# A change to a kernel

A Trainium2 kernel in raw Bass. Each change is traced through the code before it is run; then its result is given, and at the end why.

## The inputs

From the reference program:

~~~python
kernel_name = 'mk_flamingo_gated_d2_seqx_r4_ec4d10'
~~~

The reference program's inputs, by name, type and shape:

~~~text
x: float32 [4, 1024, 256]
ctx_1024: float32 [4, 77, 256]
mask_BxSxS2_bk0: bool [4, 1024, 77]
mask_1x1xSxS2_bk0: bool [1, 1, 1024, 77]
g_xattn: float32 [2]
g_ffn: float32 [2]
L0_xattn_Wq: float32 [256, 256]
L0_xattn_Wk: float32 [256, 256]
L0_xattn_Wv: float32 [256, 256]
L0_ffn_A: float32 [6, 100, 16]
L0_ffn_B: float32 [6, 16, 256]
L0_ffn_w_gate: float32 [256, 6]
L0_ffn_wt_w: float32 [256, 256]
L0_ffn_wt_b: float32 [256]
L0_ffn_wd_w: float32 [256, 256]
L0_ffn_wd_b: float32 [256]
L0_ffn_scale: float32 [1]
L1_xattn_Wv: float32 [16, 16]
L1_xattn_Wk: float32 [16, 16]
L1_xattn_Wq: float32 [16, 16]
L1_xattn_Wo: float32 [256, 256]
L1_xattn_bo: float32 [256]
L1_ffn_g_info: float32 [12, 2, 256]
L1_ffn_W_qkv: float32 [256, 768]
L1_ffn_W_proj: float32 [256, 256]
L1_ffn_b_proj: float32 [256]
~~~

## The kernel

This version passes the check below. Parts that the changes do not touch are left out, as marked.

~~~python
from contextlib import ExitStack
import numpy as np
import concourse.bass as bass
from concourse import mybir
F32 = mybir.dt.float32
BF16 = mybir.dt.bfloat16
U8 = mybir.dt.uint8
ALU = mybir.AluOpType
ACT = mybir.ActivationFunctionType
AX = mybir.AxisListType.X
B, S, C = 4, 1024, 256
KX = 77
H, D = 16, 16
E, L, R = 6, 100, 16
REG = 5
P = 128
T = B * S
NT = T // P
NC = T // 512
TB = S // P
# ... lines 21 to 27 left out
def build_program(nc, ins, out):
    ctx = ExitStack()
    with ctx:
# ... lines 31 to 34 left out
        X = sb("X", [P, NT, C])
# ... lines 36 to 39 left out
        XNT = R1[:, :].rearrange("p (j t) -> p j t", j=2)
        XN = sb("XN", [P, 2, 4, C])
        stats = sb("stats", [P, NT, 6])
        mv = sb("mv", [P, NT, 2])
        rstd = sb("rstd", [P, NT])
        mhalf = sb("mhalf", [P, NT])
        identF = sb("identF", [P, P])
        identB = sb("identB", [P, P], BF16)
        gates = sb("gates", [P, 4])
        small = sb("small", [P, 544])
        ps = ctx.enter_context(nc.psum_tensor("ps", [P, 4096], F32))
        def bank(i, n=1):
            return ps[:, 512 * i:512 * (i + n)]
# ... lines 53 to 70 left out
        ballg, wtT, wdT = wa(0, 204, 2), wa(204, 512, 2), wa(716, 512, 2)
        ballT, wg = ballg[:, :, 0:96], ballg[:, :, 96:102]
        AT, A1x = wa(1228, 100), wa(1328, 98)
        BW = sb("BW", [P, C])
        BWt = sb("BWt", [P, 2, 97])
# ... lines 76 to 89 left out
        s_gt = sem("gates_tanh")
        s_ks = sem("setup_product")
        s_ksc = sem("setup_copied")
        s_st = sem("stats_done")
        s_ag = sem("aggregated")
        s_rs = sem("rstd_done")
        s_xn = sem("chunk_normalised")
        s_tr = sem("chunk_transposed")
        s_xt = sem("chunk_transpose_copied")
# ... lines 99 to 115 left out
        s_e0 = sem("probs0")
# ... lines 117 to 119 left out
        s_x1 = sem("x1_added")
        NB16 = E * R
# ... lines 122 to 125 left out
        yg = R2f[0:NB16 + E, 0:4096]
# ... lines 127 to 139 left out
        s_wf = sem("ffn0_weights_loaded")
        s_fc = sem("ffn0_constants")
        s_xg = sem("gated_ln_added")
        s_gl = sem("gate_logits")
# ... lines 144 to 146 left out
        s_y = sem("y_product")
        s_yc = sem("y_copied")
# ... lines 149 to 404 left out
        USERS = [("score", n) for n in range(4 * SHIFT)]
# ... lines 406 to 421 left out
        def ln_chunk_buf(c):
            return XN[:, c % 2]
        @block.sync
        def _(sp):
            def load_x(b):
                sp.dma_start(X[:, TB * b:TB * b + TB, :],
# ... lines 428 to 438 left out
            sp.dma_start(wg, ins["w_gate"].rearrange("(j p) n -> p j n", p=P)).then_inc(s_wf, 16)
            sp.dma_start(ballT, ins["ballT"].rearrange("(j p) n -> p j n", p=P)).then_inc(s_wf, 16)
            sp.dma_start(wtT, ins["wtT"].rearrange("(j p) n -> p j n", p=P)).then_inc(s_wf, 16)
            sp.dma_start(wdT, ins["wdT"].rearrange("(j p) n -> p j n", p=P)).then_inc(s_wf, 16)
            sp.dma_start(AT[0:NB16, :], ins["AT"]).then_inc(s_wf, 16)
            sp.wait_ge(s_fc, 2)
            sp.dma_start(A1x[1:L, 0:NB16], ins["A1"][1:L, :]).then_inc(s_wf, 16)
            sp.dma_start(BWt[:, :, 96], ins["wt_b"].rearrange("(j p) -> p j", p=P),
                         allow_slow_non_contiguous=True).then_inc(s_wf, 16)
            sp.dma_start(BW[97:98, :], ins["wd_b"].rearrange("(a n) -> a n", a=1)).then_inc(s_wf, 16)
            sp.dma_start(fscale, ins["scale"].rearrange("(a n) -> a n", a=1).to_broadcast([P, 1])).then_inc(s_wf, 16)
            sp.dma_start(wo1[:, :, :], ins["wo1T"].rearrange("(j p) n -> p j n", p=P)).then_inc(s_w1, 16)
            sp.dma_start(wproj[:, :, :], ins["wproj"].rearrange("(j p) n -> p j n", p=P)).then_inc(s_w1, 16)
            sp.dma_start(bo1[:, :], ins["bo1"].rearrange("(a n) -> a n", a=1).to_broadcast([P, C])).then_inc(s_w1, 16)
            sp.dma_start(bp2[:, :], ins["bproj"].rearrange("(a n) -> a n", a=1).to_broadcast([P, C])).then_inc(s_w1, 16)
# ... lines 454 to 499 left out
            def write_qk(dst, c, filled, written):
                rows = slice(C * (c // 2), C * (c // 2) + C)
# ... lines 502 to 555 left out
            for k in (2, 0, 1, 3):
                for b in range(B):
                    row = TB * (B * k + b)
                    sp.dma_start(CR[k, b].rearrange("g (i n) -> i g n", n=P),
                                 clsT[row:row + TB].unsqueeze(1).to_broadcast([TB, 4, P])
# ... lines 561 to 609 left out
            def store_out(c):
                sp.wait_ge(s_x3, NC + c + 1)
                sp.dma_start(out[c // 2].rearrange("(i p) c -> p i c", p=P)[:, 4 * (c % 2):4 * (c % 2) + 4, :],
                             X[:, 4 * c:4 * c + 4, :]).then_inc(s_out, 16)
# ... lines 614 to 649 left out
        def _(pool):
            pool.memset(identF[:, :], 0.0).then_inc(s_const, 1)
# ... lines 652 to 655 left out
            pool.affine_select(out=identF[:, :], in_=identF[:, :], compare_op=ALU.not_equal, fill=1.0,
                               base=0, pattern=[[-1, P]], channel_multiplier=1).then_inc(s_const, 1)
            pool.wait_ge(s_const, 5)
            pool.tensor_copy(identB[:, :], identF[:, :]).then_inc(s_const, 1)
# ... lines 660 to 662 left out
            pool.affine_select(out=blk[:, :], in_=blk[:, :], compare_op=ALU.is_ge, fill=0.0,
                               base=15, pattern=[[16, 8]], channel_multiplier=-1).then_inc(s_const, 1)
            def ln_rstd(k, batches=range(B)):
                for b in batches:
                    v = slice(TB * b, TB * b + TB)
                    pool.wait_ge(s_ag, B * k + b + 1)
                    pool.tensor_scalar(rstd[:, v], mv[:, v, 1], LN_EPS, None, ALU.add).then_inc(s_rs, 1)
                    pool.wait_ge(s_rs, 2 * (B * k + b) + 1)
                    pool.tensor_tensor(rstd[:, v], rstd[:, v], mhalf[:, v], ALU.pow).then_inc(s_rs, 1)
            ln_rstd(0)
            pool.memset(A1x[0:L, :], 1.0).then_inc(s_fc, 1)
            pool.wait_ge(s_fc, 1)
# ... lines 675 to 681 stand in the diff
            pool.memset(tiny, TINY).then_inc(s_v1m, 1)
            pool.wait_ge(s_y, NC)
            pool.wait_ge(s_ks, 9)
            pool.memset(V1a, 0.0).then_inc(s_v1m, 1)
            pool.wait_ge(s_v1m, 2)
            pool.memset(V1a[:, :, :, D:D + 1], 1.0).then_inc(s_v1m, 1)
            for c in range(NC):
                v = slice(4 * c, 4 * c + 4)
                pool.wait_ge(s_ar, c + 1)
                pool.tensor_tensor(attn[:, v, :], attn[:, v, :], arec[:, v, :].to_broadcast([P, 4, L]),
                                   ALU.mult).then_inc(s_an, 1)
            pool.wait_ge(s_u, NC)
# ... lines 694 to 701 left out
            pool.wait_ge(s_gt, 1)
            pool.tensor_scalar(bo1[:, :], bo1[:, :], gates[:, 1:2], None, ALU.mult).then_inc(s_gb, 1)
# ... lines 704 to 723 left out
            ln_rstd(2, [0])
# ... lines 725 to 727 left out
            ln_rstd(2, [1])
# ... lines 729 to 735 left out
            ln_rstd(2, [2])
            pool.wait_ge(s_rs, 2 * (2 * B + 3))
            for m in range(2 * UNITS):
# ... lines 739 to 742 left out
                if m == 4:
                    ln_rstd(2, [3])
                    pool.wait_ge(s_rs, 2 * 3 * B)
                if m in (20, 23, 26, 29):
                    b = (m - 20) // 3
                    pool.wait_ge(s_xn, NC * 2 + 2 * b + 2)
                    xs = X[:, TB * b:TB * b + TB, :]
                    pool.tensor_tensor(xs, xs, bo1[:, :].unsqueeze(1).to_broadcast([P, TB, C]), ALU.add).then_inc(s_xb, 1)
# ... lines 751 to 761 left out
            for b in range(B):
                pool.memset(regm[0:REG, TB * b:TB * b + 1], 1.0).then_inc(s_c2, 1)
# ... lines 764 to 766 left out
            pool.tensor_scalar(bp2[:, :], bp2[:, :], gates[:, 3:4], None, ALU.mult).then_inc(s_gb, 1)
            ln_rstd(3, range(B - 1))
            for c in range(NC):
                pool.wait_ge(s_qm, c + 1)
                pool.tensor_tensor(PB2[:, c % 2, 2], resQ[:, c % 2], PB2[:, c % 2, 1], ALU.subtract).then_inc(s_ql, 1)
                if c == 1:
                    ln_rstd(3, [B - 1])
# ... lines 774 to 795 left out
            pool.wait_ge(s_xn, 4 * NC)
            for b in range(B):
                xs = X[:, TB * b:TB * b + TB, :]
                pool.tensor_tensor(xs, xs, bp2[:, :].unsqueeze(1).to_broadcast([P, TB, C]), ALU.add).then_inc(s_xb, 1)
            def divide_out(k, half):
# ... lines 801 to 803 left out
                pool.tensor_tensor(o, o, Den2[half], ALU.mult).then_inc(s_nd2, 1)
# ... lines 805 to 808 left out
                if u + 2 < UNITS:
                    pool.wait_ge(s_pv2, 2 + 16 * (u + 1))
                    stage_values(u + 2, u % 2)
            for half in range(2):
                divide_out(UNITS // 2 - 1, half)
        @block.scalar
        def _(act):
            for n, (dst, i, rows, cols) in enumerate(
                    [(kT0[:, j, :], 4 + j, P, 308) for j in range(2)]
                    + [(KW0[:, j, :], 6 + j, P, 308) for j in range(2)]):
                act.wait_ge(s_ks, n + 1)
                act.copy(dst, bank(i)[0:rows, 0:cols]).then_inc(s_ksc, 1)
# ... lines 821 to 828 stand in the diff
                    then(c)
            def probs0(b):
                act.wait_ge(s_nb0, 3 * b + 3)
                act.activation(P0[:, b, :], bank(4 + 2 * (b % 2), 2)[0:KX, :], ACT.Exp, bias=nb0[:, b:b + 1],
                               scale=1.0 / 16, accum_out=den0[:, b:b + 1]).then_inc(s_e0, 1)
            def beside_copies(c):
                if c == 1:
                    act.wait_ge(s_g, 32)
                    act.activation(gates[:, :], graw, ACT.Tanh).then_inc(s_gt, 1)
                    act.preload_act_table_set("natural_log_exp_and_others")
# ... lines 839 to 855 stand in the diff
            act.wait_ge(s_k1, 2)
            act.copy(kpart[:, 0], bank(2, 2).rearrange("p (j n) -> p j n", j=2)[:, :, 0:308]).then_inc(s_k1c, 1)
            for c in range(NC):
                act.wait_ge(s_ot, c + 1)
                act.copy(OHT[:, 512 * c:512 * c + 512], bank(4 + c % 2)[0:98, :]).then_inc(s_otc, 1)
            for c in range(NC):
                act.wait_ge(s_am, c + 1)
                for i in range(4):
                    ex = act.activation(attn[:, 4 * c + i, :], bank(4 + c % 2)[:, L * i:L * i + L], ACT.Exp,
                                        bias=amx[:, 4 * c + i, :])
                ex.then_inc(s_ae, 1)
            for c in range(NC):
                act.wait_ge(s_at, c + 1)
                act.copy(aT[:, 512 * c:512 * c + 512], bank(6 + c % 2)[0:L, :]).then_inc(s_atc, 1)
# ... lines 870 to 883 left out
            def part_h(n, src):
# ... lines 885 to 890 left out
                act.copy(parts_of(c)[:, 0, n % 2], src).then_inc(s_ph, 1)
            def part_m(n):
                act.wait_ge(s_pr, half_place(n) + 1)
                act.copy(parts_of(n // 2)[:, 1, n % 2], xres[:, n // 2 % 2, n % 2]).then_inc(s_pm, 1)
# ... lines 895 to 912 left out
            for j in range(2):
                act.copy(V1a[:, :, 8 * j:8 * j + 8, 0:D],
# ... lines 915 to 920 left out
            def stage_rows1(m):
# ... lines 922 to 924 left out
                act.copy(mrow1[:, m % 2], bank(2)[SR:SR1, :]).then_inc(s_mrs, 1)
            def copy_out1(m):
# ... lines 927 to 929 left out
                act.copy(Oe[:, m % 2], bank(7)).then_inc(s_oc, 1)
# ... lines 931 to 949 left out
            for c in range(NC):
# ... lines 951 to 953 left out
                act.copy(OnT[:, c % 2], bank(2 * (c % 2), 2).rearrange("p (j t) -> p j t", j=2)).then_inc(s_onc, 1)
            def transpose_copy(c):
                act.wait_ge(s_tr, NC * 4 + c + 1)
                act.copy(XNT3[:, :, 512 * c:512 * c + 512],
                         bank(4, 2).rearrange("p (j t) -> p j t", j=2)).then_inc(s_xt, 1)
            def copy_sums(c):
# ... lines 960 to 962 left out
                act.copy(sums, bank(0)).then_inc(s_smc, 1)
            transpose_copy(0)
            for c in range(NC):
# ... lines 966 to 971 left out
                act.copy(PB2[:, c % 2, 0], q).then_inc(s_qh, 1)
# ... lines 973 to 979 left out
                act.copy(PB2[:, c % 2, 1], resQ[:, c % 2]).then_inc(s_qm, 1)
            for c in range(NC):
# ... lines 982 to 986 left out
                act.copy(PB2[:, c % 2, 0], k_pair(c).rearrange("p (j t) -> p j t", j=2)).then_inc(s_kh, 1)
# ... lines 988 to 990 left out
                act.copy(PB2[:, c % 2, 1], resK).then_inc(s_km, 1)
# ... lines 992 to 995 left out
            for b in range(B):
# ... lines 997 to 1004 left out
                act.copy(PnT, bank(6, 2).rearrange("p (k n) -> p k n", k=TB)).then_inc(s_rpc, 1)
# ... lines 1006 to 1015 left out
            def copy_out2(u, half):
# ... lines 1017 to 1019 left out
                act.copy(Oe2[:, half, :], bank(7)).then_inc(s_oe2, 1)
# ... lines 1021 to 1037 left out
        def _(pe):
# ... lines 1039 to 1043 left out
            for j in range(2):
# ... lines 1045 to 1047 left out
                mm.then_inc(s_ks, 1)
            pe.wait_ge(s_ksc, 2)
            for j in range(2):
# ... lines 1051 to 1053 left out
                mm.then_inc(s_ks, 1)
            for n in range(2):
                for b in (2 * n, 2 * n + 1):
                    for i in range(2):
                        mm = pe.matmul(bank(4 + n)[0:KX, C * (b % 2):C * (b % 2) + C],
                                       ctxT[:, i, KX * b:KX * b + KX], wv0[:, i, :],
                                       start=(i == 0 and b % 2 == 0), stop=(i == 1), skip_group_check=True)
                mm.then_inc(s_ks, 1)
            def ln_transposes(k, then=lambda c: None, chunks=range(NC)):
                pe.wait_ge(s_const, 8)
                for c in chunks:
                    pe.wait_ge(s_xn, NC * k + c + 1)
                    if NC * k + c >= 2:
                        pe.wait_ge(s_xt, NC * k + c - 1)
                    for j in range(2):
                        for i in range(4):
                            mm = pe.transpose(bank(2 * (c % 2) + j)[:, P * i:P * i + P],
                                              ln_chunk_buf(c)[:, i, P * j:P * j + P], identF[:, :])
                    mm.then_inc(s_tr, 1)
                    then(c)
            def scores0(b):
                pe.wait_ge(s_xt, 2 * b + 2)
                if b < 2:
                    pe.wait_ge(s_ksc, 6)
                else:
                    pe.wait_ge(s_e0, b - 1)
                for q in range(2):
                    for i in range(2):
                        mm = pe.matmul(bank(4 + 2 * (b % 2) + q)[0:KX, :], KW0[:, i, KX * b:KX * b + KX],
# ... lines 1083 to 1088 stand in the diff
                    pe.wait_ge(s_xt, 6)
                if b == 1:
                    scores0(2)
                    pe.wait_ge(s_x1, 4)
                    ln_transposes(0, chunks=range(6, NC))
# ... lines 1094 to 1143 stand in the diff
            pe.wait_ge(s_bd, 3)
            pe.wait_ge(s_xt, 2 * NC)
            for j in range(2):
                mm = pe.matmul(bank(j)[:, 0:308], bd[:, 1, :], ctxT[:, j, :], start=True, stop=True)
            mm.then_inc(s_k1, 1)
            pe.wait_ge(s_k1c, 1)
            for j in range(2):
                mm = pe.matmul(bank(2 + j)[:, 0:308], bd[:, 2, :], k1T[:, j, :], start=True, stop=True)
            mm.then_inc(s_k1, 1)
            pe.wait_ge(s_gc, 7)
            for c in range(NC):
                if c >= 2:
# ... lines 1156 to 1161 left out
            def token_products(c, i, first):
                t = 512 * c + P * i
                o = bank(2 * (c % 2) + i // 2)[:, C * (i % 2):C * (i % 2) + C]
                if first:
                    for j in range(2):
                        pe.matmul(o, XNT[:, j, t:t + P], wdT[:, j, :], start=(i % 2 == 0 and j == 0), stop=False,
                                  skip_group_check=True)
                    return
                mm = pe.matmul(o, usel[:, t:t + P], BW[0:98, :], start=(c >= 2 and i % 2 == 0), stop=(c < 2),
                               skip_group_check=True)
                if c >= 2:
                    for j in range(2):
                        mm = pe.matmul(o, XNT[:, j, t:t + P], wdT[:, j, :], start=False, stop=(j == 1),
                                       skip_group_check=True)
                return mm
            pe.wait_ge(s_fc, 3 + E)
            for c in range(NC):
# ... lines 1179 to 1181 left out
                for i in range(4):
                    t = 512 * c + P * i
                    mm = pe.matmul(bank(4 + c % 2)[:, L * i:L * i + L], ysel[:, t:t + P], AT[0:NB16, :],
                                   start=(i == 0), stop=True, skip_group_check=True)
# ... lines 1186 to 1189 left out
            for c in range(NC):
# ... lines 1191 to 1193 left out
                for i in range(4):
                    mm = pe.transpose(bank(6 + c % 2)[0:L, P * i:P * i + P], attn[:, 4 * c + i, :], identF[:, :])
# ... lines 1196 to 1204 left out
            def transpose_half(n, dst):
                pe.wait_ge(s_xn, NC * 2 + n // 2 + 1)
                for i in range(4):
                    mm = pe.transpose(dst[:, P * i:P * i + P],
                                      ln_chunk_buf(n // 2)[:, i, P * (n % 2):P * (n % 2) + P], identF[:, :])
# ... lines 1210 to 1223 left out
            for j in range(2):
                for b in range(B):
                    mm = pe.matmul(bank(j)[0:KX, P * b:P * b + P], ctxT[:, j, KX * b:KX * b + KX], bd[:, 0, :],
                                   start=(b == 0), stop=True, skip_group_check=True)
# ... lines 1228 to 1240 left out
            def max_product1(u, qs):
                b, hg = u // 4, u % 4
                pe.wait_ge(s_xs[u % 3], 16 * STACK_DMAS * (u // 3 + 1))
                for q in qs:
# ... lines 1245 to 1248 left out
                    pe.matmul(o, mb1[:, P * q:P * q + P], I4, start=True, stop=False, skip_group_check=True)
                    for j in range(4):
                        mm = pe.matmul(o[:, KX * j:KX * j + KX], Xs[u % 3][0:SR, j, P * q:P * q + P],
                                       K1s[0:SR, 4 * hg + j, KX * b:KX * b + KX], start=False, stop=True,
                                       skip_group_check=True)
# ... lines 1254 to 1290 left out
            def out_transposes1(m):
# ... lines 1292 to 1294 left out
                for i in range(4):
                    mm = pe.transpose(bank(3)[:, P * i:P * i + P], Oe[:, m % 2, P * i:P * i + P], identF[:, :])
# ... lines 1297 to 1313 left out
            def transposes1(c):
                if c >= 2:
                    pe.wait_ge(s_onc, c - 1)
                for j in range(2):
                    for i in range(4):
                        mm = pe.transpose(bank(2 * (c % 2) + j)[:, P * i:P * i + P],
                                          On[:, 4 * c + i, P * j:P * j + P], identF[:, :])
# ... lines 1321 to 1325 left out
            for c in range(NC):
# ... lines 1327 to 1333 left out
                for i in range(4):
                    o = bank(4 + 2 * (c % 2) + i // 2)[:, C * (i % 2):C * (i % 2) + C]
                    for j in range(2):
                        mm = pe.matmul(o, OnT[:, c % 2, j, P * i:P * i + P], wo1[:, j, :],
                                       start=(i % 2 == 0 and j == 0), stop=(j == 1), skip_group_check=True)
                mm.then_inc(s_wo, 1)
            def transposes3(c):
                pe.wait_ge(s_xn, NC * 3 + c + 1)
                if c == 0:
                    pe.wait_ge(s_x3, NC - 1)
                else:
                    pe.wait_ge(s_xt, NC * 2 + c)
                for j in range(2):
                    for i in range(4):
                        mm = pe.transpose(bank(4 + j)[:, P * i:P * i + P],
                                          ln_chunk_buf(c)[:, i, P * j:P * j + P], identF[:, :])
# ... lines 1350 to 1361 left out
            def sim_transposes(c):
# ... lines 1363 to 1365 left out
                for i in range(4):
                    mm = pe.transpose(bank(1)[:, P * i:P * i + P], sums[:, P * i:P * i + P], identF[:, :])
                mm.then_inc(s_smt, 1)
            def projection(o, kind, c):
                for j in range(2):
                    for i in range(2):
                        mm = pe.matmul(o[:, 512 * j:512 * j + 512],
                                       wqkv[:, i, C * kind + P * j:C * kind + P * j + P],
                                       XNT3[:, i, 512 * c:512 * c + 512], start=(i == 0), stop=(i == 1))
                mm.then_inc(s_qp, 1)
            def value_projection(c):
                for i in range(4):
                    for j in range(2):
                        mm = pe.matmul(bank(6 + i // 2)[:, C * (i % 2):C * (i % 2) + C],
                                       XNT3[:, j, 512 * c + P * i:512 * c + P * i + P], wqkv[:, j, 2 * C:3 * C],
                                       start=(i % 2 == 0 and j == 0), stop=(j == 1), skip_group_check=True)
# ... lines 1382 to 1393 left out
            def register_transposes(b):
# ... lines 1395 to 1399 left out
                for k in range(TB):
                    mm = pe.transpose(bank(6 + k // 4)[:, P * (k % 4):P * (k % 4) + P], Pn[:, P * k:P * k + P],
                                      identF[:, :])
                mm.then_inc(s_rpt, 1)
            def register_values(b):
                pe.wait_ge(s_rpc, b + 1)
                for k in range(TB):
                    for j in range(2):
                        mm = pe.matmul(bank(6)[64 * j:64 * j + 64, 0:P], PnT[:, k, 64 * j:64 * j + 64],
                                       V2[:, 4 * b + 2 * j:4 * b + 2 * j + 2, k, :],
                                       start=(k == 0), stop=(k == TB - 1))
# ... lines 1411 to 1420 left out
            for c in range(NC):
                if c + 1 < NC:
                    transposes3(c + 1)
                pe.wait_ge(s_xt, NC * 2 + c + 1)
# ... lines 1425 to 1433 left out
            for c in range(NC):
                if c >= 2:
                    pe.wait_ge(s_krs, c - 1)
                else:
                    pe.wait_ge(s_xt, NC * 3)
# ... lines 1439 to 1454 left out
                if c == 3:
                    pe.wait_ge(s_sc2, 9)
                    pe.transpose(bank(0)[0:2, 0:P], mm2, identF[:, :]).then_inc(s_cp, 1)
# ... lines 1458 to 1460 left out
                if c == 5:
                    pe.wait_ge(s_sc2, CLS_DONE - 1)
                    pe.transpose(bank(0)[:, 0:P], cls.rearrange("p k i -> p (k i)"), identF[:, :]).then_inc(s_cp, 1)
# ... lines 1464 to 1468 left out
            def take_third(what, n):
                place = PLACE[what, n]
                if place >= 3:
                    before, i = USERS[place - 3]
                    pe.wait_ge(s_sfree if before == "score" else s_bfree, i + 1)
# ... lines 1474 to 1482 left out
            def max_rows(o, half):
                pe.transpose(o[0:16, 0:P], MX[:, half].rearrange("p j q -> p (j q)"), identF[:, :]).then_inc(s_turn, 1)
            def values2(u, s, j):
# ... lines 1486 to 1489 left out
                for h in range(4):
                    mm = pe.matmul(bank(7)[32 * h:32 * h + 32, :], VST[j][:, k, h, :], PR[:, s % 2, h, :],
                                   start=(k == 0), stop=(k == TB - 1))
# ... lines 1493 to 1540 left out
            def project2(i):
# ... lines 1542 to 1552 left out
                o = bank(2 * (c % 2) + q // 2)[:, C * (q % 2):C * (q % 2) + C]
                for j in range(2):
                    mm = pe.matmul(o, OT2[:, j, c // 2, 512 * (c % 2) + P * q:512 * (c % 2) + P * q + P],
                                   wproj[:, j, :], start=(q % 2 == 0 and j == 0), stop=(j == 1),
                                   skip_group_check=True)
# ... lines 1558 to 1583 left out
            pe.wait_ge(s_row[0], 16)
            pe.wait_ge(s_rgn, B)
            for i in range(4 * SHIFT):
                scores2(0, i // 4, i % 4, 0)
                if i < LEAD:
                    max_tile(n + i, 32 - LEAD + i, 0)
            pe.wait_ge(s_vst, 1)
            for s in range(SHIFT - 1):
                values2(0, s, 0)
            for u in range(UNITS):
                body_pe(u, u % 2, (u + 1) // 2 + 1, last=u + 1 == UNITS)
            for i in range(14, NT):
# ... lines 1596 to 1612 stand in the diff
                    if NC * k + c >= 2:
                        before = (0, NC, 2 * NC, 4 * NC)[k]
                        halves = 4 if c in (2, 3) else 2 * (c - 1)
                        dve.wait_ge(s_tr, before + (halves if k == 2 and c >= 2 else c - 1))
                    if k == 1 and c >= 2:
                        dve.wait_ge(s_xg, c - 1)
                    for i in range(4):
                        ins_ = dve.tensor_scalar(ln_chunk_buf(c)[:, i, :], X[:, 4 * c + i, :],
                                                 mv[:, 4 * c + i, 0:1], rstd[:, 4 * c + i:4 * c + i + 1],
                                                 ALU.subtract, ALU.mult)
                    ins_.then_inc(s_xn, 1)
                    then(c)
            def stats0(b):
                dve.wait_ge(s_x[b], 16)
                for i in range(TB * b, TB * b + TB):
                    dve.bn_stats(stats[:, i, :], X[:, i, :]).then_inc(s_st, 1)
                for i in range(TB * b, TB * b + TB):
                    dve.wait_ge(s_st, i + 1)
                    ins_ = dve.bn_aggr(mv[:, i, :], stats[:, i, :])
                ins_.then_inc(s_ag, 1)
            def maximum0(b):
                sc = bank(4 + 2 * (b % 2), 2)[0:KX, :]
                dve.wait_ge(s_s0, b + 1)
                dve.copy_predicated(sc, M0[:, b, :], masked.to_broadcast([KX, S])).then_inc(s_nb0, 1)
                dve.wait_ge(s_nb0, 3 * b + 1)
                dve.tensor_reduce(mx0[:, b:b + 1], sc, AX, ALU.max).then_inc(s_nb0, 1)
                dve.wait_ge(s_nb0, 3 * b + 2)
                dve.tensor_scalar(nb0[:, b:b + 1], mx0[:, b:b + 1], -1.0 / 16, None, ALU.mult).then_inc(s_nb0, 1)
            def scale_values0(b):
                dve.wait_ge(s_e0, b + 1)
                dve.reciprocal(rd0[:, b:b + 1], den0[:, b:b + 1]).then_inc(s_rd0, 1)
                dve.wait_ge(s_rd0, b + 1)
                dve.tensor_scalar(V0s[:, b, :], V0[:, b, :], rd0[:, b:b + 1], gates[0:KX, 0:1],
                                  ALU.mult, ALU.mult).then_inc(s_v0, 1)
            stats0(0)
            stats0(1)
            ln_chunks(0, range(2), lambda c: None)
            stats0(2)
            stats0(3)
            ln_chunks(0, range(2, 4), lambda c: None)
            dve.wait_ge(s_const, 8)
            dve.wait_ge(s_m0, 64)
            dve.wait_ge(s_gt, 1)
            maximum0(0)
            ln_chunks(0, range(4, 6), lambda c: None)
# ... lines 1658 to 1681 stand in the diff
                                  w16[:, i, :].unsqueeze(1).to_broadcast([P, 8, 16]),
                                  blk[:, :].unsqueeze(2).to_broadcast([P, 8, 16]), ALU.mult).then_inc(s_bd, 1)
            G = bank(7)[:, 0:E * NT].rearrange("p (i e) -> p i e", e=E)
            dve.wait_ge(s_fc, 2 + E)
            dve.wait_ge(s_gl, NC)
            dve.tensor_reduce(gmx, G, AX, ALU.max).then_inc(s_gc, 1)
            dve.wait_ge(s_gc, 1)
            dve.tensor_tensor(eq6, G, gmx.unsqueeze(2).to_broadcast([P, NT, E]), ALU.is_equal).then_inc(s_gc, 1)
            dve.wait_ge(s_gc, 2)
            dve.tensor_tensor(eq6, eq6, wtie.unsqueeze(1).to_broadcast([P, NT, E]), ALU.mult).then_inc(s_gc, 1)
            dve.wait_ge(s_gc, 3)
            dve.tensor_reduce(gm2, eq6, AX, ALU.max).then_inc(s_gc, 1)
            dve.wait_ge(s_gc, 4)
            dve.tensor_tensor(eq6, eq6, gm2.unsqueeze(2).to_broadcast([P, NT, E]), ALU.is_equal).then_inc(s_gc, 1)
            dve.wait_ge(s_gc, 5)
            dve.tensor_copy(OH96[:, :, 0:NB16].rearrange("p i (e r) -> p i e r", e=E),
                            eq6.unsqueeze(3).to_broadcast([P, NT, E, R])).then_inc(s_gc, 1)
            dve.memset(OH96[:, :, NB16:98], 1.0).then_inc(s_gc, 1)
            for c in range(NC):
                dve.wait_ge(s_otc, c + 1)
                v = slice(512 * c, 512 * c + 512)
                dve.tensor_tensor(ysel[:, v], ysel[:, v], OHT[0:NB16, v], ALU.mult).then_inc(s_ys, 1)
# ... lines 1704 to 1712 left out
            def attn_sum(c):
                v = slice(4 * c, 4 * c + 4)
                dve.wait_ge(s_ae, c + 1)
                dve.tensor_reduce(asum[:, v, :], attn[:, v, :], AX, ALU.add).then_inc(s_as, 1)
# ... lines 1717 to 1726 left out
            for c in range(NC):
                v = slice(512 * c, 512 * c + 512)
                dve.wait_ge(s_u, c + 1)
                dve.tensor_tensor(usel[:, v], bank(4 + c % 2)[0:98, :], OHT[:, v], ALU.mult).then_inc(s_us, 1)
            def add_zero_factor(c):
                dve.wait_ge(s_z1, c + 1)
                dve.tensor_tensor(comb[:, c % 3], comb[:, c % 3], zfix[c % 2], ALU.add).then_inc(s_z2, 1)
            def add_log(c):
                xs = X[:, 4 * c:4 * c + 4, :].rearrange("p i n -> p (i n)")
                dve.wait_ge(s_ln, c + 1)
                dve.scalar_tensor_tensor(xs, comb[:, c % 3], gates[:, 2:3], xs, ALU.mult, ALU.add).then_inc(s_x2, 1)
            def stats2(b):
                dve.wait_ge(s_x2, 2 * b + 2)
                for i in range(TB * b, TB * b + TB):
                    dve.bn_stats(stats[:, i, :], X[:, i, :]).then_inc(s_st, 1)
                for i in range(TB * b, TB * b + TB):
                    dve.wait_ge(s_st, NT * 2 + i + 1)
                    ins_ = dve.bn_aggr(mv[:, i, :], stats[:, i, :])
                ins_.then_inc(s_ag, 1)
# ... lines 1746 to 1758 left out
            dve.tensor_scalar(mb1, M1u, -1.0, BIG, ALU.add, ALU.mult).then_inc(s_mk1, 1)
            add_log(2)
            ln_chunks(2, [0, 1], lambda c: None)
# ... lines 1762 to 1771 left out
            ln_chunks(2, [2], lambda c: None)
            add_zero_factor(7)
            add_log(6)
            ln_chunks(2, [3], lambda c: None)
# ... lines 1776 to 1790 left out
            def normalise1(m):
# ... lines 1792 to 1799 left out
                dst = On[:, TB * b + 4 * q:TB * b + 4 * q + 4, 64 * hg:64 * hg + 64]
                dve.tensor_tensor(dst.rearrange("p q (j d) -> p q j d", j=4), O[:, :, :, 0:D],
                                  rc1.unsqueeze(3).to_broadcast([P, 4, 4, D]), ALU.mult).then_inc(s_on, 1)
# ... lines 1803 to 1807 left out
            for m in range(2 * UNITS):
# ... lines 1809 to 1811 left out
                if m in CHUNKS:
                    ln_chunks(2, [CHUNKS[m]], lambda c: None)
# ... lines 1814 to 1822 left out
            dve.tensor_tensor(qg2, qgc, qgc, ALU.mult).then_inc(s_qc, 1)
# ... lines 1824 to 1829 left out
            def x3_batch(b):
                for c in (2 * b, 2 * b + 1):
                    dve.wait_ge(s_wo, c + 1)
                    dve.wait_ge(s_xb, b + 1)
                    xs = X[:, 4 * c:4 * c + 4, :]
                    dve.scalar_tensor_tensor(xs, bank(4 + 2 * (c % 2), 2).rearrange("p (i n) -> p i n", i=4),
                                             gates[:, 1:2], xs, ALU.mult, ALU.add).then_inc(s_x3, 1)
                dve.wait_ge(s_x3, 2 * b + 2)
            def stats3(tiles):
                for i in tiles:
                    dve.bn_stats(stats[:, i, :], X[:, i, :]).then_inc(s_st, 1)
            def aggregate3(b):
                for i in range(TB * b, TB * b + TB):
                    dve.wait_ge(s_st, NT * 3 + i + 1)
                    ins_ = dve.bn_aggr(mv[:, i, :], stats[:, i, :])
                ins_.then_inc(s_ag, 1)
            for b in range(B):
                x3_batch(b)
                if b + 1 < B:
                    stats3(range(TB * b, TB * b + TB))
                    aggregate3(b)
                if b == 0:
                    dve.wait_ge(s_qc, 4)
                    dve.tensor_tensor(qgn, qgn, qgc, ALU.mult).then_inc(s_qc, 1)
                    dve.wait_ge(s_qc, 5)
                    for j in range(2):
                        dve.tensor_scalar(qgb[:, j, :], blk32, qgn[:, j:j + 1], None, ALU.mult).then_inc(s_qc, 1)
                if b == 2:
                    ln_chunks(3, range(2), lambda c: None)
# ... lines 1859 to 1864 left out
            for c in range(NC):
                if c + 2 < NC:
                    ln_chunks(3, [c + 2], lambda c: None)
# ... lines 1868 to 1877 left out
                if c < 2:
                    stats3(range(NT - TB + 4 * c, NT - TB + 4 * c + 4))
# ... lines 1880 to 1884 left out
            def link(ins_, wait=True):
                ch[0] += 1
                ins_.then_inc(s_sc2, 1)
                if wait:
                    dve.wait_ge(s_sc2, ch[0])
            def class_chain(c):
# ... lines 1891 to 1897 left out
                if c == 2:
                    link(dve.tensor_tensor(dt2, dt2, rn2, ALU.mult))
                    link(dve.tensor_reduce(simr, dt2.rearrange("p (i h) -> p i h", h=H), AX, ALU.add))
                    link(dve.tensor_scalar(simc, simr, 1.0 / H, None, ALU.mult))
                    link(dve.scalar_tensor_tensor(tmp32, regm, -BIG, simc, ALU.mult, ALU.add))
                    link(dve.tensor_reduce(mm2[:, 0:1], tmp32, AX, ALU.max))
                    link(dve.scalar_tensor_tensor(tmp32, regm, BIG, simc, ALU.mult, ALU.add))
                    link(dve.tensor_reduce(mm2[:, 1:2], tmp32, AX, ALU.min))
                    link(dve.tensor_scalar(mm2[:, 1:2], mm2[:, 1:2], -1.0, None, ALU.mult))
                if c == 3:
                    dve.wait_ge(s_cp, 1)
                    link(dve.tensor_reduce(mmr, bank(0)[0:2, 0:P], AX, ALU.max))
                    link(dve.tensor_scalar(mmd, identF[0:2, 0:2], mmr, None, ALU.mult))
                if c == 4:
                    dve.wait_ge(s_cp, 2)
                    link(dve.tensor_copy(mmb, bank(1)[:, 0:2]))
                    link(dve.tensor_tensor(rng, mmb[:, 0:1], mmb[:, 1:2], ALU.add))
                    link(dve.reciprocal(rrg, rng))
                    link(dve.tensor_scalar(simc, simc, mmb[:, 1:2], rrg, ALU.add, ALU.mult))
                    link(dve.tensor_scalar(tmp32, simc, 0.9, None, ALU.is_gt))
                    link(dve.tensor_scalar(simr, regm, -1.0, 1.0, ALU.mult, ALU.add))
                    link(dve.tensor_tensor(tmp32, tmp32, simr, ALU.mult))
                    link(dve.tensor_tensor(cls[:, 1, :], tmp32, regm, ALU.add))
                    link(dve.tensor_scalar(cls[:, 0, :], cls[:, 1, :], -1.0, 1.0, ALU.mult, ALU.add))
                    link(dve.tensor_scalar(cls[:, 2, :], tmp32, -BIG, None, ALU.mult))
                    link(dve.tensor_scalar(cls[:, 3, :], cls[:, 0, :], -BIG, None, ALU.mult))
# ... lines 1924 to 1926 left out
            def register_operands():
                dve.memset(W[:, 2560:3328], 0.0).then_inc(s_qrr, 1)
                dve.wait_ge(s_qrr, B + 1)
                for j in range(2):
                    dve.tensor_tensor(Qbd[:, :, j, 0:8 * REG].rearrange("p b (g r) -> p b g r", g=8),
                                      QR[:, j].unsqueeze(2).to_broadcast([P, B, 8, REG]),
                                      blk[:, :].unsqueeze(1).unsqueeze(3).to_broadcast([P, B, 8, REG]),
                                      ALU.mult).then_inc(s_qrr, 1)
                dve.tensor_reduce(rmask, Rfull, AX, ALU.add).then_inc(s_c2, 1)
                dve.tensor_reduce(Rsel, Rfull.rearrange("p g r -> p r g"), AX, ALU.add).then_inc(s_c2, 1)
                dve.wait_ge(s_c2, 8 + B)
            def register_maximum(b):
# ... lines 1939 to 1941 left out
                dve.tensor_scalar(rnm[:, b:b + 1], rmx[:, b:b + 1], -0.25, None, ALU.mult).then_inc(s_rm, 1)
# ... lines 1943 to 1965 left out
            def register_masked(b):
# ... lines 1967 to 1972 left out
                for j in range(2):
                    v = slice(64 * j, 64 * j + 64)
                    dve.scalar_tensor_tensor(omk[v, j].rearrange("p (g d) -> p g d", g=8),
                                             bank(6)[v, 0:P].rearrange("p (g d) -> p g d", g=8), rrd[v, b:b + 1],
                                             rmask[v].unsqueeze(2).to_broadcast([64, 8, D]), ALU.mult,
                                             ALU.mult).then_inc(s_rk, 1)
            def register_kept(b):
                dve.wait_ge(s_rsm, b + 1)
                dve.tensor_scalar(regT[:, :, b, :], bank(7)[:, 0:2 * REG].rearrange("p (j r) -> p j r", j=2), 0.5,
                                  None, ALU.mult).then_inc(s_rgn, 1)
# ... lines 1983 to 1988 left out
            def rows_turn(n, o, half, free):
                turn_wait(n)
                dve.tensor_scalar(mro[:, half, :], o[0:16, 0:P], -1.0, None, ALU.mult).then_inc(free, 1)
# ... lines 1992 to 2022 left out
            def average_registers(batches):
                for j in range(2):
                    o = OT2[:, j, batches, 0:REG]
                    dve.scalar_tensor_tensor(o, o, 0.5, regT[:, j, batches, :], ALU.mult, ALU.add).then_inc(s_avg, 1)
            def x4_chunk(c):
                dve.wait_ge(s_wo, NC + c + 1)
                dve.wait_ge(s_xb, B + c // 2 + 1)
                xs = X[:, 4 * c:4 * c + 4, :]
                dve.scalar_tensor_tensor(xs, bank(2 * (c % 2), 2).rearrange("p (i n) -> p i n", i=4),
                                         gates[:, 3:4], xs, ALU.mult, ALU.add).then_inc(s_x3, 1)
# ... lines 2033 to 2093 left out
~~~

## The check

Each version is built for the chip and then run in the instruction-level simulator with its race detector on. The run must end, and the outputs must be finite and agree with the reference within bounds. A version can fail by a data race, a semaphore race, a deadlock, NaN or inf, wrong values, a read of memory that it has not written, or a refusal by the build. The simulator fills memory that was never written with NaN and refuses most reads of bytes that still belong to an earlier tile. The race detector takes semaphore waits and drains, with what follows from them, as order. Queue order serves between TensorE's matmuls and transposes, except in the row-tile case below; on another engine it does not order a compute instruction's write after an earlier compute instruction's read, whatever the distance. It also counts as data races, when nothing orders them, two engines on one PSUM bank and 32-partition quadrant, reads included; two matmuls from different row tiles of one tiling mode into one bank and quadrant; and two Pool instructions in which different Q7 cores both read or both write the same 16 partitions, the cores being counted from each operand's start partition. A wait on an engine's compute instruction covers its earlier compute instructions. Most reads of SBUF or PSUM bytes last written under another tensor's name are refused, padding included.

## Change 1, to the kernel above

~~~diff
--- before.py
+++ after.py
@@ -675,7 +675,19 @@
             pool.memset(A1x[0:1, 0:97], 0.0).then_inc(s_fc, 1)
             for e in range(E):
                 pool.memset(wtie[:, e:e + 1], float(E - e)).then_inc(s_fc, 1)
-            ln_rstd(1)
+            def gated_ln(c):
+                pool.wait_ge(s_xn, NC + c + 1)
+                pool.wait_ge(s_gt, 1)
+                xs = X[:, 4 * c:4 * c + 4, :]
+                pool.scalar_tensor_tensor(xs, ln_chunk_buf(c), gates[:, 2:3], xs, ALU.mult, ALU.add).then_inc(s_xg, 1)
+            ln_rstd(1, [0, 1])
+            gated_ln(0)
+            gated_ln(1)
+            ln_rstd(1, [2])
+            gated_ln(2)
+            ln_rstd(1, [3])
+            for c in range(3, NC):
+                gated_ln(c)
             pool.wait_ge(s_fc, 2 + E)
             pool.wait_ge(s_wf, 16 * 9)
             pool.tensor_scalar(AT[0:NB16, :], AT[0:NB16, :], C ** -0.5, None, ALU.mult).then_inc(s_fc, 1)
@@ -821,8 +833,8 @@
             for n in range(2):
                 act.wait_ge(s_ks, 5 + n)
                 act.copy(V0[:, 2 * n:2 * n + 2, :], bank(4 + n)[0:KX, :].rearrange("p (b n) -> p b n", b=2)).then_inc(s_ksc, 1)
-            def ln_copy(k, then=lambda c: None):
-                for c in range(NC):
+            def ln_copy(k, then=lambda c: None, chunks=range(NC)):
+                for c in chunks:
                     act.wait_ge(s_tr, NC * k + c + 1)
                     act.copy(XNT[:, :, 512 * c:512 * c + 512],
                              bank(2 * (c % 2), 2).rearrange("p (j t) -> p j t", j=2)).then_inc(s_xt, 1)
@@ -839,17 +851,20 @@
                 if c in (3, 5):
                     probs0((c - 3) // 2)
             ln_copy(0, beside_copies)
-            for b in range(2, B):
-                probs0(b)
-            for j in range(2):
-                act.wait_ge(s_ks, 6 + j + 1)
-                act.copy(BWt[:, j, 0:NB16], bank(4 + j)[:, 0:NB16]).then_inc(s_ksc, 1)
-            act.wait_ge(s_ks, 6 + 3)
-            act.copy(BW[0:97, :], bank(6)[0:97, 0:C]).then_inc(s_ksc, 1)
             def y_copy(c):
                 act.wait_ge(s_y, c + 1)
                 act.copy(yg[:, 512 * c:512 * c + 512], bank(5 + c % 2)[0:NB16 + E, :]).then_inc(s_yc, 1)
-            ln_copy(1, lambda c: y_copy(c - 1) if c >= 1 else None)
+            probs0(2)
+            ln_copy(1, chunks=range(2))
+            probs0(3)
+            y_copy(0)
+            for j in range(2):
+                act.wait_ge(s_ks, 6 + j + 1)
+                act.copy(BWt[:, j, 0:NB16], bank(4)[:, NB16 * j:NB16 * j + NB16]).then_inc(s_ksc, 1)
+            act.wait_ge(s_ks, 6 + 3)
+            act.copy(BW[0:97, :], bank(4)[0:97, C:2 * C]).then_inc(s_ksc, 1)
+            y_copy(1)
+            ln_copy(1, lambda c: y_copy(c - 1) if c >= 3 else None, range(2, NC))
             y_copy(NC - 1)
             act.wait_ge(s_k1, 1)
             act.copy(k1T, bank(0, 2).rearrange("p (j n) -> p j n", j=2)[:, :, 0:308]).then_inc(s_k1c, 1)
@@ -1083,6 +1098,34 @@
                                        XNT[:, i, S * b + 512 * q:S * b + 512 * q + 512],
                                        start=(i == 0), stop=(i == 1))
                 mm.then_inc(s_s0, 1)
+            def y_and_gates(c):
+                pe.wait_ge(s_xt, NC + c + 1)
+                if c >= 2:
+                    pe.wait_ge(s_yc, c - 1)
+                else:
+                    pe.wait_ge(s_wf, 16 * 9)
+                    pe.wait_ge(s_e0, 3 + c)
+                for j in range(2):
+                    mm = pe.matmul(bank(5 + c % 2)[0:NB16 + E, :], ballg[:, j, :], XNT[:, j, 512 * c:512 * c + 512],
+                                   start=(j == 0), stop=(j == 1))
+                mm.then_inc(s_y, 1)
+            def gates_back(c):
+                pe.wait_ge(s_yc, c + 1)
+                for i in range(4 * c, 4 * c + 4):
+                    mm = pe.matmul(bank(7)[:, E * i:E * i + E], yg[:, P * i:P * i + P],
+                                   identF[0:NB16 + E, NB16:NB16 + E], start=(i == 0), stop=True,
+                                   skip_group_check=True)
+                mm.then_inc(s_gl, 1)
+            def expert_products():
+                for j in range(2):
+                    for i in range(2):
+                        mm = pe.matmul(bank(4)[:, NB16 * j:NB16 * j + NB16], wtT[:, i, P * j:P * j + P], ballT[:, i, :],
+                                       start=(j == 0 and i == 0), stop=(i == 1), skip_group_check=True)
+                    mm.then_inc(s_ks, 1)
+                pe.wait_ge(s_ksc, 8)
+                for j in range(2):
+                    mm = pe.matmul(bank(4)[0:97, C:2 * C], BWt[:, j, :], wdT[:, j, :], start=(j == 0), stop=(j == 1))
+                mm.then_inc(s_ks, 1)
             ln_transposes(0, lambda c: scores0(c // 2) if c in (1, 3) else None, range(6))
             for b in range(B):
                 if b == 0:
@@ -1094,50 +1137,34 @@
                     pe.wait_ge(s_xt, NC)
                 if b == 2:
                     scores0(3)
+                    ln_transposes(1, chunks=range(2))
+                if b == 3:
+                    y_and_gates(0)
+                    expert_products()
                 pe.wait_ge(s_v0, b + 1)
                 for g in range(4):
                     n = 4 * b + g
                     if n >= 4:
                         pe.wait_ge(s_x1, n - 3)
+                    if b == 2:
+                        pe.wait_ge(s_xt, NC + 1 + g // 2)
                     for i in range(2):
                         q = P * (2 * g + i)
                         mm = pe.matmul(bank(g)[:, C * i:C * i + C], P0[:, b, q:q + P], V0s[:, b, :],
                                        start=(i == 0), stop=True, skip_group_check=True)
                     mm.then_inc(s_o0, 1)
-            pe.wait_ge(s_wf, 16 * 9)
-            pe.wait_ge(s_e0, B)
-            for j in range(2):
-                for i in range(2):
-                    mm = pe.matmul(bank(4 + j)[:, 0:NB16], wtT[:, i, P * j:P * j + P], ballT[:, i, :],
-                                   start=(i == 0), stop=(i == 1))
-                mm.then_inc(s_ks, 1)
-            pe.wait_ge(s_ksc, 8)
-            for j in range(2):
-                mm = pe.matmul(bank(6)[0:97, 0:C], BWt[:, j, :], wdT[:, j, :], start=(j == 0), stop=(j == 1))
-            mm.then_inc(s_ks, 1)
-            pe.wait_ge(s_x1, 4 * B)
-            pe.wait_ge(s_ksc, 9)
-            def y_and_gates(c):
-                pe.wait_ge(s_xt, NC + c + 1)
-                if c >= 2:
-                    pe.wait_ge(s_yc, c - 1)
-                for j in range(2):
-                    mm = pe.matmul(bank(5 + c % 2)[0:NB16 + E, :], ballg[:, j, :], XNT[:, j, 512 * c:512 * c + 512],
-                                   start=(j == 0), stop=(j == 1))
-                mm.then_inc(s_y, 1)
-            def gates_back(c):
-                pe.wait_ge(s_yc, c + 1)
-                for i in range(4 * c, 4 * c + 4):
-                    mm = pe.matmul(bank(7)[:, E * i:E * i + E], yg[:, P * i:P * i + P],
-                                   identF[0:NB16 + E, NB16:NB16 + E], start=(i == 0), stop=True,
-                                   skip_group_check=True)
-                mm.then_inc(s_gl, 1)
             def with_y(c):
                 if c >= 1:
                     y_and_gates(c - 1)
                 if c >= 2:
                     gates_back(c - 2)
-            ln_transposes(1, with_y)
+            y_and_gates(1)
+            pe.wait_ge(s_e0, B)
+            gates_back(0)
+            pe.wait_ge(s_x1, 4 * B - 2)
+            ln_transposes(1, chunks=[2])
+            pe.wait_ge(s_x1, 4 * B)
+            ln_transposes(1, with_y, range(3, NC))
             y_and_gates(NC - 1)
             gates_back(NC - 2)
             gates_back(NC - 1)
@@ -1596,17 +1623,6 @@
                 project2(i)
         @block.vector
         def _(dve):
-            def ln_stats(k, before):
-                for b in range(B):
-                    before(b)
-                    for i in range(TB * b, TB * b + TB):
-                        dve.bn_stats(stats[:, i, :], X[:, i, :]).then_inc(s_st, 1)
-                    for i in range(TB * b, TB * b + TB):
-                        dve.wait_ge(s_st, NT * k + i + 1)
-                        ins_ = dve.bn_aggr(mv[:, i, :], stats[:, i, :])
-                    ins_.then_inc(s_ag, 1)
-                    if k >= 1 and b == 2:
-                        ln_chunks(k, range(2), lambda c: None)
             def ln_chunks(k, chunks, then):
                 for c in chunks:
                     dve.wait_ge(s_rs, 2 * (B * k + c // 2) + 2)
@@ -1658,24 +1674,36 @@
             maximum0(1)
             scale_values0(0)
             ln_chunks(0, range(6, NC), lambda c: None)
-            def xattn0_batch(b):
-                if 1 <= b < B - 1:
-                    maximum0(b + 1)
+            def add_values0(b):
                 for g in range(4):
                     dve.wait_ge(s_o0, 4 * b + g + 1)
                     xs = X[:, TB * b + 2 * g:TB * b + 2 * g + 2, :]
                     dve.tensor_tensor(xs, bank(g).rearrange("p (i c) -> p i c", i=2), xs, ALU.add).then_inc(s_x1, 1)
-                if b + 1 < B:
-                    scale_values0(b + 1)
                 dve.wait_ge(s_x1, 4 * b + 4)
-            def gated_ln(c):
-                dve.wait_ge(s_xn, NC + c + 1)
-                xs = X[:, 4 * c:4 * c + 4, :]
-                dve.scalar_tensor_tensor(xs, ln_chunk_buf(c), gates[:, 2:3], xs, ALU.mult, ALU.add).then_inc(s_xg, 1)
-            ln_stats(1, xattn0_batch)
-            for c in range(2):
-                gated_ln(c)
-            ln_chunks(1, range(2, NC), gated_ln)
+            def stats1(b):
+                for i in range(TB * b, TB * b + TB):
+                    dve.bn_stats(stats[:, i, :], X[:, i, :]).then_inc(s_st, 1)
+                for i in range(TB * b, TB * b + TB):
+                    dve.wait_ge(s_st, NT + i + 1)
+                    ins_ = dve.bn_aggr(mv[:, i, :], stats[:, i, :])
+                ins_.then_inc(s_ag, 1)
+            add_values0(0)
+            scale_values0(1)
+            stats1(0)
+            maximum0(2)
+            add_values0(1)
+            scale_values0(2)
+            ln_chunks(1, range(2), lambda c: None)
+            maximum0(3)
+            stats1(1)
+            add_values0(2)
+            scale_values0(3)
+            stats1(2)
+            ln_chunks(1, [2], lambda c: None)
+            add_values0(3)
+            ln_chunks(1, [3], lambda c: None)
+            stats1(3)
+            ln_chunks(1, range(4, NC), lambda c: None)
             dve.wait_ge(s_w1, 16 * 28)
             for i in range(3):
                 dve.tensor_tensor(bd[:, i, :].rearrange("p (g d) -> p g d", g=8),
~~~

### Trace

1. The diff, hunk by hunk.
- Pool: `ln_rstd(1)` is split, and a new Pool `gated_ln(c)` reads XN and gates, writes X and increments `s_xg`.
- ACT `ln_copy`: gains `chunks`.
- ACT body: new order is `probs0(2)`, copies of chunks 0-1 for k=1, `probs0(3)`, `y_copy(0)`, two BWt copies now from bank 4, BW copy from bank 4 columns 256:512, `y_copy(1)`, then the rest.
- PE definitions: `y_and_gates`, `gates_back` and `expert_products` move up; the last now uses only bank 4.
- PE loop: k=1 transposes of chunks 0-1 at b=2; `y_and_gates(0)` and `expert_products()` at b=3; new `s_xt` waits. The old block goes, with its waits on `s_wf`, `s_e0`, `s_x1` and `s_ksc` 9.
- DVE: `ln_stats` and the DVE `gated_ln` go; `add_values0` and `stats1` are written out in a new order.

2. Pool `gated_ln`. It waits `s_xn` 9+c and `s_gt` 1. X chunk c was last read on DVE by `ln_chunks(1,[c])`, and `s_xn` covers that and the earlier bn_stats. Operands are SBUF fp32 on 128 partitions, so there is no PSUM operand and each Q7 core keeps its own partitions. The Trainium skill does not say whether Pool takes `scalar_tensor_tensor`; some doubt stays.

3. Is XN overwritten under Pool's read? For c=2, DVE waits `s_tr` 8+1=9 and `s_xg` 1; for c=3, 10 and 2; for c=7, 14 and 6. For k=2, chunk 0, DVE waits `s_rs` 18, which comes from `ln_rstd(2,[0])`, later on Pool than `gated_ln(7)`. Closed by that wait.

4. DVE order. `ln_chunks(1, 0..1)` needs `s_rs` 10, from Pool's b=0 part, which needs `s_ag` 5 from `stats1(0)`, already issued. Pool then needs `s_ag` 6 from `stats1(1)`, which follows `maximum0(3)`; that needs `s_s0` 4 from `scores0(3)`, issued ahead of the k=1 transposes. Chunk 2 needs `s_rs` 12, `s_xg` 1. Chunk 4 needs `s_rs` 14, `s_xg` 3, and Pool reaches `gated_ln(2)` on `s_xn` 11. Chunk 6 needs `s_rs` 16 and `s_ag` 8, and `stats1(3)` stands before it. No cycle.

5. stats and mv reuse on DVE. Each `stats1(b)` waits on its own `s_st` before bn_aggr writes mv, which covers earlier DVE reads of mv. Rewriting stats[:, i] comes after a wait on DVE's own `s_x1` 4 or later, past the k=0 bn_aggr reads. X for batch 3 is covered by `dve.wait_ge(s_x1, 4 * b + 4)`, value 16.

6. Banks 0-3 at b=2. Transposes of chunk 0 (banks 0, 1) wait `s_xn` 9, which DVE raises after its wait on `s_x1` 8, so batch 1's values are out of the banks. The b=2 products wait `NC + 1 + g // 2`: 9, 9, 10, 10, matching the ACT copies of banks 0/1 and 2/3. Chunk 2's transposes wait `s_x1` 14, the reads of banks 0 and 1 at b=3; chunk 3 waits 16. All ordered.

7. XNT overwritten early? Columns 0:1024 are read by `scores0(0)`; the ACT copy waits `s_tr` 9, a later PE instruction, and the Trainium skill's TensorE page says matmuls start and complete in program order. Covered.

8. `y_and_gates(0)`: bank 5 was last read by `probs0(2)`, and `s_e0` 3 is waited. `y_and_gates(1)` uses bank 6 after `s_e0` 4. `gates_back(0)` uses bank 7 after `s_e0` 4 and `s_yc` 1. The nine `s_wf` DMAs need only `s_fc` 2, raised before Pool's new code.

9. `y_copy(0)` writes yg columns 0:512 of R2f before batch 3's value products. Does R2 also hold P0 or V0s? Those definitions are left out; this stays open.

10. `expert_products`, accumulation. j=0 writes bank 4 columns 0:96, with start only on its first matmul; j=1 writes 96:192 without start, finds clear bits and overwrites, then accumulates. Values are right. The third product starts in columns 256:512 after `s_ksc` 8, when both BWt copies are out.

11. `expert_products`, engines. `s_ks` stands at 6 after setup (2+2+2). `mm.then_inc(s_ks, 1)` sits inside `for j`, so j=0 raises it to 7, and PE goes straight on to the j=1 matmuls into `bank(4)[:, 96:192]`. ACT's copy waits `s_ks` 6+0+1 = 7 and reads `bank(4)[:, 0:96]`. Is there a wait that keeps PE's j=1 write off the bank during that read, or ACT's read behind it? PE's next wait is `pe.wait_ge(s_ksc, 8)`, after j=1. ACT's earlier waits, `s_nb0` 12 and `s_y` 1, precede j=0 or come from elsewhere, and give nothing about j=1. `s_ks` 8 is waited only for the second copy. So nothing orders ACT's read of bank 4, partitions 0-127, against PE's two j=1 matmuls in bank 4, partitions 0-127.

12. Do disjoint columns save it? The Trainium skill's PSUM page says a TensorE write and a ScalarE access to one bank and quadrant collide even at disjoint columns, and the check counts that pair as a race. Before the change the products sat in `bank(4 + j)`, so the copy of bank 4 ran beside writes to bank 5.

13. The remaining copies. BW is read after `s_ks` 9, the last product in bank 4. `y_copy(2)` follows copy 3 on ACT; `y_and_gates(2)` waits `s_xt` 11 and `s_yc` 1. PE's transpose of chunk 4 waits `s_xt` 11. No hang.

14. Weighing: the one established fault is the unordered pair on PSUM bank 4, present on every schedule as missing order. The R2 alias and the Pool opcode are only unresolved doubts. The forecast is a data race reported between the first BWt copy on ACT and the j=1 products on PE.

Verdict before the run: it fails with a data race (chance of passing: 5 in 100).

### Result

The version was refused by the build.

~~~text
ValueError: I-1467: Engine Pool is invalid for TensorScalarPtr instruction. Must be DVE. A scalar_tensor_tensor runs only on the Vector engine (DVE), and the compiler refuses the program. Use nc.vector.scalar_tensor_tensor
  line 2119, in kernel: build_program(nc, args, out)
  line 649, in build_program: @block.gpsimd
  line 684, in _: gated_ln(0)
  line 682, in gated_ln: pool.scalar_tensor_tensor(xs, ln_chunk_buf(c), gates[:, 2:3], xs, ALU.mult, ALU.add).then_inc(s_xg, 1)
~~~

## Trying a fix

The build refuses `pool.scalar_tensor_tensor` at `gated_ln(0)`: it runs only on the Vector engine. The change set this off by moving the fused multiply-add from DVE into Pool's `gated_ln`; step 2 left that as a doubt. Pool already takes `tensor_scalar` with a gate column and `tensor_tensor`, so these two keep the work on Pool. Scaling XN in place needs PE's transposes finished, `s_tr` at `NC + c + 1`, since they read the unscaled chunk. The sum needs a semaphore after the scaling; `s_xg` must stay one per chunk for `ln_chunks`, so `s_gt`, past its count of 1, serves. The refusal also hides step 11's race: ACT's first `BWt` copy starts at `s_ks` 7 beside the j=1 products in bank 4. Both copies have to wait for 8.

~~~diff
--- before.py
+++ after.py
@@ -680,5 +680,8 @@
                 pool.wait_ge(s_gt, 1)
                 xs = X[:, 4 * c:4 * c + 4, :]
-                pool.scalar_tensor_tensor(xs, ln_chunk_buf(c), gates[:, 2:3], xs, ALU.mult, ALU.add).then_inc(s_xg, 1)
+                pool.wait_ge(s_tr, NC + c + 1)
+                pool.tensor_scalar(ln_chunk_buf(c), ln_chunk_buf(c), gates[:, 2:3], None, ALU.mult).then_inc(s_gt, 1)
+                pool.wait_ge(s_gt, c + 2)
+                pool.tensor_tensor(xs, ln_chunk_buf(c), xs, ALU.add).then_inc(s_xg, 1)
             ln_rstd(1, [0, 1])
             gated_ln(0)
@@ -860,5 +863,5 @@
             y_copy(0)
             for j in range(2):
-                act.wait_ge(s_ks, 6 + j + 1)
+                act.wait_ge(s_ks, 6 + 2)
                 act.copy(BWt[:, j, 0:NB16], bank(4)[:, NB16 * j:NB16 * j + NB16]).then_inc(s_ksc, 1)
             act.wait_ge(s_ks, 6 + 3)
~~~

Both Pool forms already stand in the passing kernel. `s_tr` orders PE's reads of XN before the scaling, and `s_xg` still guards DVE's refill. Pool raises `s_gt` only after waiting for its 1, so other waits for 1 stay sound. PE's chunk transposes never wait for the same chunk's `s_xg`, so no cycle appears. With `s_ks` 8, bank 4 is read only after both products. The main risk left is R2's unprinted layout from step 9; a pass is likelier than not. Chance of passing: 77 in 100.

The patched version passed the check.

The run confirms that Pool takes the two-instruction form and that the patched version meets the check; it was not run on a chip. The refusal is cured with the work still on Pool. Given up: Pool's update of a chunk now waits for PE's transposes of it, and the first `BWt` copy waits for the j=1 products. The bank 4 hunk was not tested alone. "`s_xg` still guards DVE's refill" holds within k=1; at k=2 `s_rs` 18 guards chunks 0 and 1. That no left-out line raises `s_gt`, or waits for it beyond 1, cannot be read from the printed code; the pass alone bears it out.

## Why change 1 failed

A `scalar_tensor_tensor` runs only on the Vector engine; the rule comes from the build's message. Operand placement plays no part: the message names the engine and the instruction alone. The refusal comes while the program is being built, so no wait or increment was exercised.

Before the change the same arithmetic stood as `dve.scalar_tensor_tensor(...)`. The engine was what made it legal.

On a chip. The build refuses this version, so no program exists and nothing reaches a chip.

The trace in hindsight. Step 2 met the deciding question, whether Pool takes `scalar_tensor_tensor`, and left it as a doubt. Memory and partitions were checked; the instruction's engine was not settled. The printed code gave a warning: every `scalar_tensor_tensor` in the printed parts of the passing kernel is on `dve`, while Pool's printed arithmetic uses `tensor_scalar` and `tensor_tensor`. That is a hint only.

Step 14 then ranked a race above this doubt, although a build refusal is met before any race can be detected. Its forecast of a reported data race, and the verdict's, were false.

The race of steps 11 and 12 agrees with the printed code, but no run reported it, since the failing version was never built. The patched version lacks it: both copies wait `6 + 2`, so both products are done first, and `s_ksc` still reaches 8. The patched version's pass also answers step 9's open question for the check: the early `y_copy(0)` was not reported.

To carry over. When a change moves an instruction to another engine, settle whether that engine accepts that instruction at all before tracing its waits; a `scalar_tensor_tensor` on any engine but DVE is refused by the build.
